# Four graph network layers over 2500 nodes and 80000 edges

A Trainium2 kernel in raw Bass, and a series of changes to it. Each change is traced through the code, then its result is given.

The kernel runs eleven phases in turn, each ended by clearing its semaphores and by `nc.all_engine_barrier()`. Node features stay in `k.xs` and edge sums in `k.agg`, both [128, 20, 257] with one column block per window of 128 nodes. The edge phases walk 644 steps: rows are gathered by DMA, a one-hot matrix is made on VectorE, TensorE reduces by matmul into PSUM, and the sum is added into `k.agg`. `nodes_ball` walks the 20 windows on VectorE, TensorE and ScalarE, with two-slot scratch buffers `junk`, `part`, `uT`, `turn` and `prod` chosen by `w % 2`. Within a phase, order between engines comes from counted semaphores; the Trainium skill, page "PSUM — Partial Sum Buffer", states that the ScalarE and VectorE queues are strict FIFO, that matmuls complete in program order, and that an increment on an engine instruction fires at its completion.

## The inputs

The reference program's inputs, by name, type and shape:

~~~text
x: float32 [2500, 256]
src: int32 [80000]
dst: int32 [80000]
edge_attr_384: float32 [80000, 384]
edge_attr_64: float32 [80000, 64]
edge_weight: float32 [80000]
L0_gnn_W_l: float32 [256, 256]
L0_gnn_W_r: float32 [256, 256]
L0_gnn_b_r: float32 [256]
L1_gnn_W_edge: float32 [256, 384]
L1_gnn_b_edge: float32 [256]
L1_gnn_W_node: float32 [256, 256]
L1_gnn_b_node: float32 [256]
L1_gnn_base_weight: float32 [256, 256]
L1_gnn_spline_weight: float32 [256, 256, 7]
L1_gnn_spline_scaler: float32 [256, 256]
L2_gnn_weight: float32 [256, 256]
L2_gnn_bias: float32 [256]
L3_gnn_W1: float32 [320, 256]
L3_gnn_b1: float32 [256]
L3_gnn_W2: float32 [256, 256]
L3_gnn_b2: float32 [256]
L3_gnn_Wg: float32 [320, 256]
L3_gnn_bg: float32 [256]
L3_gnn_gamma: float32 [256]
L3_gnn_beta: float32 [256]
~~~

## The kernel

This version passes the check below. Parts that the changes do not touch are left out, as marked.

~~~python
from contextlib import ExitStack
import concourse.bass as bass
from concourse import mybir
FP32 = mybir.dt.float32
BF16 = mybir.dt.bfloat16
I32 = mybir.dt.int32
ALU = mybir.AluOpType
ACT = mybir.ActivationFunctionType
P = 128
N = 2500
E = 80000
D = 256
DC = D // P
DE1 = 384
KC1 = DE1 // P
DE3 = 64
W = -(-N // P)
TAIL = N - (W - 1) * P
T = E // P
STEPS = T + W - 1
SC = -(-STEPS // P)
SP_ = SC * P
AW = D + 1
LN_EPS = 1e-5
NB = 7
def rounds(eng, n):
    yield 0
    with eng.Fori(1, n) as i:
        yield i
def wait(eng, sem, value):
    if not isinstance(value, int) or value > 0:
        eng.wait_ge(sem, value)
class Chain:
    def __init__(self, eng, sem):
        self.eng, self.sem, self.n, self.r = eng, sem, 0, 0
    def __call__(self, ins):
        ins.then_inc(self.sem, 1)
        self.n += 1
        self.eng.wait_ge(self.sem, self.r + self.n)
    def loop(self, count, per):
        base = self.n
        with self.eng.Fori(0, count) as i:
            self.r, self.n = i * per + base, 0
            yield i
            assert self.n == per, self.n
        self.r, self.n = 0, base + count * per
class Parts:
    pass
def at(t, i, width=None):
    cols = slice(None) if width is None else slice(0, width)
    if isinstance(i, int):
        return t[:, i, cols]
    return t[:, bass.DynSlice(i, 1), cols].rearrange("p o f -> p (o f)")
def col(t, i):
    return t[:, bass.DynSlice(i, 1)]
def setup(nc, k, sb, ps, sem, dram):
    k.iota = sb("iota", [P, P], FP32)
    k.ident = sb("ident", [P, P], FP32)
    k.ones = sb("ones", [P, P], FP32)
    k.xs = sb("xs", [P, W, AW], FP32)
    k.stats = sb("stats", [P, W, 6], FP32)
    k.agg = sb("agg", [P, W, AW], FP32)
    k.src_t = sb("src_t", [P, SP_], I32)
    k.dst_t = sb("dst_t", [P, SP_], I32)
    k.rel_t = sb("rel_t", [P, SP_], FP32)
    k.ew_t = sb("ew_t", [P, SP_], FP32)
    k.tile_row = sb("tile_row", [1, SP_], I32)
    k.win_row = sb("win_row", [1, SP_], I32)
# ... lines 69 to 77 left out
    k.b13 = sb("b13", [P, 2 * D], FP32)
    weights = [(k.wl, k.wl_t), (k.wr, k.wr_t), (k.wn, k.wn_t), (k.we, k.we_t), (k.wbase, k.base_t), (k.scaler, k.scaler_t),
               (k.w2l, k.w2l_t), (k.w2, k.w2_in), (k.w13[:, :, 0:D], k.w1[0:D, :]), (k.w13[:, :, D:2 * D], k.wg[0:D, :])]
    biases = [(k.br[:, :], k.b_r), (k.bn[:, :], k.b_node), (k.be[:, :], k.b_edge), (k.bias2[:, :], k.l2_bias), (k.b2[:, :], k.b2_in),
              (k.gamma[:, :], k.gamma_in), (k.beta[:, :], k.beta_in), (k.b13[:, 0:D], k.b1), (k.b13[:, D:2 * D], k.bg)]
    QT = T // (T // 5)
    TP = T // QT
    ctx = ExitStack()
    def tmp(name, shape, dt):
        return ctx.enter_context(nc.sbuf_tensor(name, shape, dt))
    with ctx:
# ... lines 89 to 105 left out
        pcount = ctx.enter_context(nc.psum_tensor("pcount", [P, 2, 512], FP32))
        ptile = ctx.enter_context(nc.psum_tensor("ptile", [P, SC], FP32))
        ptr = ctx.enter_context(nc.psum_tensor("ptr", [P, 4, P], FP32))
# ... lines 109 to 120 left out
        with nc.Block() as block:
            @block.sync
            def _(sp):
                sp.dma_start(dst_tiles[:, :, :], k.dst.rearrange("(p q e) -> p q e", q=QT, e=P)).then_inc(dst_loaded, 16)
                sp.dma_start(k.xs[:, 0:W - 1, 0:D], k.x[0:(W - 1) * P, :].rearrange("(w p) f -> p w f", p=P)).then_inc(loaded, 16)
                sp.wait_ge(xs_zero, 1)
                sp.dma_start(k.xs[0:TAIL, W - 1, 0:D], k.x[(W - 1) * P:N, :]).then_inc(loaded, 16)
                n = 2
                for dst, src in weights:
                    sp.dma_start(dst[:, :, :], src.rearrange("(c p) o -> p c o", p=P)).then_inc(loaded, 16)
                    n += 1
                for kk in range(NB):
                    sp.dma_start(k.wsp[:, kk, :, :], k.spline_t[kk].rearrange("(c p) o -> p c o", p=P)).then_inc(loaded, 16)
                    n += 1
                for dst, src in ((k.w1b, k.w1[D:D + DE3, :]), (k.wgb, k.wg[D:D + DE3, :])):
                    sp.dma_start(dst, src).then_inc(loaded, 16)
                    n += 1
                for dst, src in biases:
                    sp.dma_start(dst, src[None, :].broadcast_to([P, D])).then_inc(loaded, 16)
                    n += 1
                sp.wait_ge(loaded, 16 * n)
            @block.gpsimd
            def _(pool):
                nc.gpsimd.iota(k.iota[:, :], [[1, P]], base=0, channel_multiplier=0, allow_small_or_imprecise_dtypes=True).then_inc(iotas, 1)
                nc.gpsimd.iota(part[:, :], [[1, 1]], base=0, channel_multiplier=1, allow_small_or_imprecise_dtypes=True).then_inc(iotas, 1)
                nc.gpsimd.iota(tile_id[:, :], [[1, QT]], base=0, channel_multiplier=QT, allow_small_or_imprecise_dtypes=True).then_inc(iotas, 1)
                nc.gpsimd.iota(step_row[:, :], [[1, SP_]], base=0, channel_multiplier=0, allow_small_or_imprecise_dtypes=True).then_inc(iotas, 1)
# ... lines 148 to 216 left out
def set_indices(nc, act, n_rounds, slots, idx, table, idx_set, used):
    for i in rounds(act, n_rounds):
        for j in range(slots):
            wait(act, used, i * slots + j + 1 - slots)
            nc.scalar.activation(idx[:, j:j + 1], col(table, i * slots + j), ACT.Copy).then_inc(idx_set, 1)
def gather(nc, pool, n_rounds, slots, idx, idx_set, issued, rows, table, gathered):
    for i in rounds(pool, n_rounds):
        for j in range(slots):
            pool.wait_ge(idx_set, i * slots + j + 1)
            pool.sem_inc(issued, 1)
            nc.gpsimd.indirect_dma_start(rows[:, j, :], None, table, bass.IndirectOffsetOnAxis(idx[:, j:j + 1], 0)
                                         ).then_inc(gathered[j], 16)
def edges_mean(nc, k, sb, ps, sem):
    R = 7
    LAG = 3
    ROUNDS = STEPS // R
    ctx = ExitStack()
    with ctx:
        rows = ctx.enter_context(nc.sbuf_tensor("l0_rows", [P, R, AW], FP32))
        hot = ctx.enter_context(nc.sbuf_tensor("l0_hot", [P, R, P], FP32))
        idx = ctx.enter_context(nc.sbuf_tensor("l0_idx", [P, R], I32))
        seg = [ctx.enter_context(nc.psum_tensor(f"l0_seg{j}", [P, 512], FP32)) for j in range(R)]
# ... lines 239 to 245 left out
        with nc.Block() as block:
            @block.gpsimd
            def _(pool):
                pool.wait_ge(ones_set, 1)
                gather(nc, pool, ROUNDS, R, idx, idx_set, issued, rows[:, :, 0:D], k.x, gathered)
            @block.scalar
            def _(act):
                set_indices(nc, act, ROUNDS, R, idx, k.src_t, idx_set, summed)
            @block.vector
            def _(dve):
                nc.vector.memset(rows[:, :, D:AW], 1.0).then_inc(ones_set, 1)
                def add(s, j):
                    dve.wait_ge(summed, s + 1)
                    wait(dve, added, s)
                    w = dve.value_load(k.win_row[0:1, bass.DynSlice(s, 1)], min_val=0, max_val=W - 1)
                    nc.vector.tensor_tensor(at(k.agg, w), at(k.agg, w), seg[j][:, 0:AW], ALU.add).then_inc(added, 1)
                for i in rounds(dve, ROUNDS):
                    for j in range(R):
# ... lines 264 to 271 left out
            def _(pe):
                for i in rounds(pe, ROUNDS):
                    for j in range(R):
                        s = i * R + j
                        wait(pe, added, s + 1 - R)
                        pe.wait_ge(hot_ready, s + 1)
                        pe.wait_ge(gathered[j], 16 * i + 16)
                        nc.tensor.matmul(seg[j][:, 0:AW], hot[:, j, :], rows[:, j, :], start=True, stop=True).then_inc(summed, 1)
def nodes_mean(nc, k, sb, ps, sem):
    ctx = ExitStack()
    with ctx:
        def tmp(name, shape, dt=FP32):
            return ctx.enter_context(nc.sbuf_tensor(name, shape, dt))
# ... lines 285 to 287 left out
        turn = ctx.enter_context(nc.psum_tensor("n0_turn", [P, 4, P], FP32))
        prod = ctx.enter_context(nc.psum_tensor("n0_prod", [P, 512], FP32))
# ... lines 290 to 292 left out
        with nc.Block() as block:
            @block.vector
            def _(dve):
                link = Chain(dve, ch)
                link(nc.vector.tensor_scalar(rc[:, :], k.agg[:, :, D], 1.0, None, ALU.max))
                link(nc.vector.reciprocal(rc[:, :], rc[:, :]))
                for w in link.loop(W, 3):
                    nc.vector.tensor_scalar(mean[:, :], at(k.agg, w, D), col(rc, w), None, ALU.mult).then_inc(mean_ready, 1)
                    dve.wait_ge(multiplied, w + 1)
                    link(nc.vector.tensor_tensor(at(k.xs, w, D), at(k.xs, w, D), prod[:, 0:D], ALU.add))
                    link(nc.vector.tensor_tensor(at(k.xs, w, D), at(k.xs, w, D), k.br[:, :], ALU.add))
                    link(nc.vector.bn_stats(at(k.stats, w), at(k.xs, w, D)))
                link(nc.vector.memset(k.agg[:, :, :], 0.0))
# ... lines 306 to 321 left out
            def _(pool):
                for w in rounds(pool, W):
                    wait(pool, turned, w)
                    nc.gpsimd.tensor_copy(row[:, :], at(k.xs, w, D)).then_inc(brought, 1)
            @block.scalar
            def _(act):
                with act.Fori(0, W) as w:
                    act.wait_ge(turned, w + 1)
                    nc.scalar.activation(opT[:, :, :], turn[:, :, :], ACT.Copy).then_inc(copied, 1)
        layernorm(nc, k, sem, "n0", k.wn, k.bn, D, k.h)
def layernorm(nc, k, sem, tag, weight, bias, width, table):
    ctx = ExitStack()
    with ctx:
        def tmp(name, shape, dt=FP32):
            return ctx.enter_context(nc.sbuf_tensor(tag + name, shape, dt))
# ... lines 337 to 341 left out
            def _(act):
                act.wait_ge(ch, 2)
                nc.scalar.activation(rstd[:, :], rstd[:, :], ACT.Sqrt).then_inc(rooted, 1)
# ... lines 345 to 358 left out
def project(nc, k, sem, tag, weight, bias, width, table):
    ctx = ExitStack()
    with ctx:
        def tmp(name, shape, dt=FP32):
            return ctx.enter_context(nc.sbuf_tensor(tag + name, shape, dt))
# ... lines 364 to 366 left out
        turn = [ctx.enter_context(nc.psum_tensor(f"{tag}_lturn{b}", [P, DC, P], FP32)) for b in range(2)]
        prod = [ctx.enter_context(nc.psum_tensor(f"{tag}_lprod{b}", [P, 512], FP32)) for b in range(2)]
# ... lines 369 to 372 left out
            def _(act):
                with act.Fori(0, W // 2) as i:
                    for b in range(2):
                        act.wait_ge(turned, i * 2 + b + 1)
                        nc.scalar.activation(opT[:, b, :, :], turn[b][:, :, :], ACT.Copy).then_inc(copied, 1)
            @block.vector
            def _(dve):
                with dve.Fori(0, W // 2) as i:
                    for b in range(2):
                        w = i * 2 + b
                        dve.wait_ge(multiplied, w + 1)
                        nc.vector.tensor_tensor(at(made, w), prod[b][:, 0:width], bias[:, 0:width], ALU.add).then_inc(added, 1)
            @block.gpsimd
            def _(pool):
                for i in rounds(pool, W // 2):
                    for b in range(2):
                        w = i * 2 + b
                        wait(pool, turned, w - 1)
                        nc.gpsimd.tensor_copy(row[:, b, :], at(k.xs, w, D)).then_inc(brought, 1)
# ... lines 392 to 407 left out
            def _(sp):
                sp.wait_ge(added, W)
                sp.dma_start(table.rearrange("(w p) f -> p w f", p=P), made[:, :, :]).then_inc(stored, 16)
                sp.wait_ge(stored, 16)
def accumulate(nc, k, dve, s, seg, width, summed, added):
    dve.wait_ge(summed, s + 1)
    wait(dve, added, s)
    w = dve.value_load(k.win_row[0:1, bass.DynSlice(s, 1)], min_val=0, max_val=W - 1)
    nc.vector.tensor_tensor(at(k.agg, w, width), at(k.agg, w, width), seg[:, 0:width], ALU.add).then_inc(added, 1)
def edges_spline(nc, k, sb, ps, sem):
    R = 4
    LAG = 3
    ROUNDS = STEPS // R
    ctx = ExitStack()
    with ctx:
        def tmp(name, shape, dt=FP32):
            return ctx.enter_context(nc.sbuf_tensor(name, shape, dt))
# ... lines 425 to 430 left out
        prod = [ctx.enter_context(nc.psum_tensor(f"l1_prod{j}", [P, 512], FP32)) for j in range(R)]
        seg = [ctx.enter_context(nc.psum_tensor(f"l1_seg{j}", [P, 512], FP32)) for j in range(R)]
# ... lines 433 to 436 left out
        with nc.Block() as block:
# ... lines 438 to 447 left out
            def _(pool):
                gather(nc, pool, ROUNDS, R, idx, idx_set, issued, rows, k.h, gathered)
            @block.scalar
            def _(act):
                set_indices(nc, act, ROUNDS, R, idx, k.src_t, idx_set, msg_ready)
            @block.vector
            def _(dve):
                def message(s, j):
                    dve.wait_ge(multiplied, s + 1)
                    nc.vector.tensor_tensor(edge[:, j, :], prod[j][:, 0:D], k.be[:, :], ALU.add).then_inc(biased, 1)
                    dve.wait_ge(gathered[j], (s - j) // R * 16 + 16 if isinstance(s, int) else (s - j) * (16 // R) + 16)
                    dve.wait_ge(biased, s + 1)
                    nc.vector.tensor_tensor(msg[:, j, :], edge[:, j, :], rows[:, j, :], ALU.mult).then_inc(msg_ready, 1)
# ... lines 461 to 472 left out
                def segment(s, j):
                    pe.wait_ge(msg_ready, s + 1)
                    pe.wait_ge(hot_ready, s + 1)
                    nc.tensor.matmul(seg[j][:, 0:D], hot[:, j, :], msg[:, j, :], start=True, stop=True).then_inc(summed, 1)
# ... lines 477 to 489 left out
def nodes_spline(nc, k, sb, ps, sem):
    ctx = ExitStack()
    with ctx:
        def tmp(name, shape, dt=FP32):
            return ctx.enter_context(nc.sbuf_tensor(name, shape, dt))
# ... lines 495 to 503 left out
        turn = [ctx.enter_context(nc.psum_tensor(f"n1_turn{b}", [P, D], FP32)) for b in range(2)]
        prod = [ctx.enter_context(nc.psum_tensor(f"n1_prod{b}", [P, 512], FP32)) for b in range(2)]
# ... lines 506 to 509 left out
        with nc.Block() as block:
            @block.gpsimd
            def _(pool):
                for i in rounds(pool, W // 2):
                    for b in range(2):
                        w = i * 2 + b
                        wait(pool, turned, w - 1)
                        nc.gpsimd.tensor_copy(row[:, b, :], at(k.agg, w, D)).then_inc(brought, 1)
            @block.scalar
            def _(act):
# ... lines 520 to 541 left out
                def take(w, b):
                    dve.wait_ge(multiplied, w + 1)
                    nc.vector.tensor_tensor(at(k.xs, w, D), at(k.xs, w, D), prod[b][:, 0:D], ALU.add).then_inc(xs_in, 1)
                    dve.wait_ge(xs_in, w + 1)
                    nc.vector.bn_stats(at(k.stats, w), at(k.xs, w, D))
# ... lines 547 to 566 left out
                def turn_rows(w, b):
                    pe.wait_ge(brought, w + 1)
                    wait(pe, silu_in, w - 1)
                    wait(pe, dist_in, w - 1)
                    for c in range(DC):
                        last = nc.tensor.transpose(turn[b][:, c * P:(c + 1) * P], row[:, b, c * P:(c + 1) * P], k.ident[:, :])
                    last.then_inc(turned, 1)
# ... lines 574 to 594 left out
MIN_NORM = 1e-15
BALL_EPS = 1e-5
Z_MAX = 1.0 - 1e-7
ROOT_MIN = 2.0 ** -60
class Linked:
    def __init__(self, eng, sem, per):
        self.eng, self.sem, self.per = eng, sem, per
    def start(self, h):
        self.base, self.n = h * self.per, 0
    def __call__(self, ins):
        ins.then_inc(self.sem, 1)
        self.n += 1
        assert self.n <= self.per
        self.eng.wait_ge(self.sem, self.base + self.n)
def norms(nc, k, sem):
    normed, stored = sem("x2_normed"), sem("x2_stored")
    with nc.sbuf_tensor("x2_junk", [P, 2, D], FP32) as junk, nc.Block() as block:
        @block.scalar
        def _(act):
            for w in range(W):
                wait(act, normed, w - 1)
                nc.scalar.activation(junk[:, w % 2, :], k.xs[:, w, 0:D], ACT.Square, accum_out=k.xs[:, w, D:AW]).then_inc(normed, 1)
        @block.sync
        def _(sp):
            sp.wait_ge(normed, W)
            sp.dma_start(k.x2_table.rearrange("(w p) f -> p w f", p=P), k.xs[:, :, :]).then_inc(stored, 16)
            sp.wait_ge(stored, 16)
def edges_ball(nc, k, sb, ps, sem):
    H = 7
    R = 2 * H
    ROUNDS = STEPS // R
    LAG = H + 2
    ctx = ExitStack()
    with ctx:
        def tmp(name, shape, dt=FP32):
            return ctx.enter_context(nc.sbuf_tensor(name, shape, dt))
# ... lines 631 to 639 left out
        turn = [ctx.enter_context(nc.psum_tensor(f"l2_turn{j}", [P, 512], FP32)) for j in range(2)]
        base = [ctx.enter_context(nc.psum_tensor(f"l2_base{j}", [P, 512], FP32)) for j in range(2)]
        seg = [ctx.enter_context(nc.psum_tensor(f"l2_seg{j}", [P, 512], FP32)) for j in range(2)]
# ... lines 643 to 647 left out
        def ticks(eng):
            for i in rounds(eng, ROUNDS):
                for b in range(2):
                    for j in range(H):
                        yield i * R + b * H + j, i, b, j
        with nc.Block() as block:
# ... lines 654 to 664 left out
            def _(act):
                def copy_hot(s, slot):
                    act.wait_ge(turned, s + 1)
                    wait(act, expanded, s - 1)
                    nc.scalar.activation(hotT[:, slot % 2, :], turn[slot % 2][:, 0:P], ACT.Copy).then_inc(hotT_in, 1)
                def scale_rows(s, h, slot):
                    b, j = slot // H, slot % H
                    act.wait_ge(factors_in, h + 1)
                    wait(act, summed, s - 1)
                    nc.scalar.activation(scaled[:, slot % 2, :], rows[:, slot, 0:D], ACT.Copy, scale=fsrc[:, b, j:j + 1]).then_inc(scaled_in, 1)
                def roots(h, b):
                    act.wait_ge(squared, h + 1)
                    nc.scalar.activation(root[:, b, :], q[:, b, :], ACT.Ln).then_inc(logq_in, 1)
                    act.wait_ge(logq_in, h + 1)
                    nc.scalar.activation(root[:, b, :], root[:, b, :], ACT.Exp, scale=0.5).then_inc(root_in, 1)
                def logs(h, b):
                    act.wait_ge(z_in, h + 1)
                    nc.scalar.activation(la[:, b, :], z[:, b, :], ACT.Ln, bias=1.0, scale=1.0)
                    nc.scalar.activation(lb[:, b, :], z[:, b, :], ACT.Ln, bias=1.0, scale=-1.0).then_inc(logs_in, 1)
                copy_hot(0, 0)
                copy_hot(1, 1)
                for s, i, b, j in ticks(act):
# ... lines 687 to 689 left out
                    if not isinstance(i, int) or s >= LAG:
                        scale_rows(s - LAG, h - 1 if j >= 2 else h - 2, (slot - LAG) % R)
                    if j == H - 1:
                        roots(h, b)
# ... lines 694 to 697 left out
                    scale_rows(s, s // H, s % R)
            @block.vector
            def _(dve):
                A, B, C = Linked(dve, cha, 9), Linked(dve, chb, 5), Linked(dve, chc, 7)
                V = nc.vector
                def one_hot(s, slot):
                    wait(dve, summed, s + 1 - R)
                    V.tensor_scalar(hot[:, slot, :], k.iota[:, :], col(k.rel_t, s), None, ALU.is_equal).then_inc(hot_ready, 1)
                def inner(s, i, slot):
                    b, j = slot // H, slot % H
                    dve.wait_ge(gathered[slot], i * 16 + 16)
                    dve.wait_ge(expanded, s + 1)
                    wait(dve, dotted, s - 1)
                    V.tensor_tensor_reduce(out=junk[:, slot % 2, :], in0=rows[:, slot, 0:D], in1=base[slot % 2][:, 0:D], scale=1.0, scalar=0.0,
                                           op0=ALU.mult, op1=ALU.add, accum_out=dot[:, b, j:j + 1])
                    V.tensor_copy(dst2[:, b, j:j + 1], base[slot % 2][:, D:AW]).then_inc(dotted, 1)
                def before_root(h, b):
                    A.start(h)
                    src2 = rows[:, b * H:(b + 1) * H, D]
                    dve.wait_ge(dotted, h * H + H)
                    A(V.scalar_tensor_tensor(gap[:, b, :], dot[:, b, :], -2.0, src2, ALU.mult, ALU.add))
                    A(V.tensor_tensor(prod2[:, b, :], dst2[:, b, :], src2, ALU.mult))
                    A(V.tensor_tensor(q[:, b, :], gap[:, b, :], dst2[:, b, :], ALU.add))
                    A(V.scalar_tensor_tensor(den[:, b, :], dot[:, b, :], -2.0, prod2[:, b, :], ALU.mult, ALU.add))
                    A(V.tensor_scalar(q[:, b, :], q[:, b, :], 0.0, None, ALU.max))
# ... lines 723 to 768 left out
            def _(pe):
                def turn_hot(s, slot):
                    pe.wait_ge(hot_ready, s + 1)
                    wait(pe, hotT_in, s - 1)
                    nc.tensor.transpose(turn[slot % 2][:, 0:P], hot[:, slot, :], k.ident[:, :]).then_inc(turned, 1)
                def expand(s, slot):
                    w = pe.value_load(k.win_row[0:1, bass.DynSlice(s, 1)], min_val=0, max_val=W - 1)
                    pe.wait_ge(hotT_in, s + 1)
                    wait(pe, dotted, s - 1)
                    nc.tensor.matmul(base[slot % 2][:, 0:AW], hotT[:, slot % 2, :], at(k.xs, w), start=True, stop=True).then_inc(expanded, 1)
                def segment(s, slot):
                    b, j = slot // H, slot % H
                    pe.wait_ge(scaled_in, s + 1)
                    wait(pe, added, s - 1)
                    nc.tensor.matmul(seg[slot % 2][:, 0:D], hot[:, slot, :], scaled[:, slot % 2, :], start=True, stop=True)
                    nc.tensor.matmul(seg[slot % 2][:, D:AW], hot[:, slot, :], fdst[:, b, j:j + 1], start=True, stop=True).then_inc(summed, 1)
# ... lines 785 to 795 left out
def nodes_ball(nc, k, sb, ps, sem):
    ctx = ExitStack()
    with ctx:
        def tmp(name, shape, dt=FP32):
            return ctx.enter_context(nc.sbuf_tensor(name, shape, dt))
# ... lines 801 to 805 left out
        S = {n: tmp("n2_" + n, [P, W]) for n in (
# ... lines 807 to 809 left out
        turn = [ctx.enter_context(nc.psum_tensor(f"n2_turn{b}", [P, D], FP32)) for b in range(2)]
        prod = [ctx.enter_context(nc.psum_tensor(f"n2_prod{b}", [P, 512], FP32)) for b in range(2)]
# ... lines 812 to 814 left out
        def v(name):
            return S[name][:, :]
        with nc.Block() as block:
            @block.vector
            def _(dve):
                link = Chain(dve, ch)
                V = nc.vector
                def tt(out, a, b, op):
                    link(V.tensor_tensor(v(out), v(a), v(b), op))
                def ts(out, a, s1, s2, op0, op1=None):
                    link(V.tensor_scalar(v(out), v(a), s1, s2, op0, op1) if op1 is not None else V.tensor_scalar(v(out), v(a), s1, None, op0))
                def rec(out, a):
                    link(V.reciprocal(v(out), v(a)))
                def by_scalar(n):
                    dve.sem_inc(args_ready, 1)
                    dve.wait_ge(function_in, n)
                def artanh2(out, a, n):
                    ts("z", a, Z_MAX, None, ALU.min)
                    by_scalar(n)
                    tt(out, "la", "lb", ALU.subtract)
                x2 = k.xs[:, :, D]
                for w in range(W):
                    V.scalar_tensor_tensor(k.agg[:, w, 0:D], k.xs[:, w, 0:D], k.agg[:, w, D:AW], k.agg[:, w, 0:D], ALU.mult, ALU.subtract
                                           ).then_inc(combined, 1)
                    dve.wait_ge(combined, w + 1)
                    wait(dve, part_in, w - 1)
                    V.tensor_tensor_reduce(out=part[:, w % 2, :], in0=k.xs[:, w, 0:D], in1=k.agg[:, w, 0:D], scale=1.0, scalar=0.0,
                                           op0=ALU.mult, op1=ALU.add, accum_out=S["xm"][:, w:w + 1]).then_inc(part_in, 1)
                link(V.tensor_scalar(v("il"), x2, -1.0, 1.0, ALU.mult, ALU.add))
                link(V.tensor_copy(v("t2"), v("il")))
# ... lines 845 to 848 left out
                ts("il", "il", 2.0, None, ALU.mult)
                dve.wait_ge(s2_in, W)
                by_scalar(1)
                tt("un", "un", "il", ALU.mult)
# ... lines 853 to 870 left out
                for w in range(W):
                    V.tensor_scalar(part[:, w % 2, :], k.agg[:, w, 0:D], S["c2"][:, w:w + 1], None, ALU.mult).then_inc(combined, 1)
                    dve.wait_ge(combined, W + w + 1)
                    V.scalar_tensor_tensor(k.agg[:, w, 0:D], k.xs[:, w, 0:D], S["c1"][:, w:w + 1], part[:, w % 2, :], ALU.mult, ALU.subtract
                                           ).then_inc(u_in, 1)
                link(V.tensor_tensor_reduce(out=part[:, 0, :], in0=k.bias2[:, :], in1=k.bias2[:, :], scale=1.0, scalar=0.0,
                                            op0=ALU.mult, op1=ALU.add, accum_out=bs["n2"][:, :]))
                by_scalar(3)
                link(V.tensor_scalar(bs["n"][:, :], bs["n"][:, :], MIN_NORM, None, ALU.max))
                by_scalar(4)
                link(V.reciprocal(bs["n"][:, :], bs["n"][:, :]))
                link(V.tensor_tensor(bs["t"][:, :], bs["t"][:, :], bs["n"][:, :], ALU.mult))
                link(V.tensor_scalar(bball[:, :], k.bias2[:, :], bs["t"][:, 0:1], None, ALU.mult))
                link(V.tensor_tensor(bs["y2"][:, :], bs["t"][:, :], bs["t"][:, :], ALU.mult))
                link(V.tensor_tensor(bs["y2"][:, :], bs["y2"][:, :], bs["n2"][:, :], ALU.mult))
                for w in range(W):
                    dve.wait_ge(mx_in, w + 1)
                    dve.wait_ge(part_in, W + w - 1)
                    V.tensor_tensor_reduce(out=part[:, w % 2, :], in0=mx[:, w, :], in1=bball[:, :], scale=1.0, scalar=0.0,
                                           op0=ALU.mult, op1=ALU.add, accum_out=S["mb"][:, w:w + 1]).then_inc(part_in, 1)
                dve.wait_ge(part_in, 2 * W)
                by_scalar(5)
                ts("xn", "xn", MIN_NORM, None, ALU.max)
                ts("mxn", "mxn", MIN_NORM, None, ALU.max)
                artanh2("f", "xn", 6)
                rec("xn", "xn")
                tt("f", "f", "xn", ALU.mult)
                tt("f", "f", "mxn", ALU.mult)
                by_scalar(7)
                rec("mxn", "mxn")
                tt("f", "f", "mxn", ALU.mult)
                tt("xn2", "f", "f", ALU.mult)
                tt("xn2", "xn2", "mxn2", ALU.mult)
                tt("xy", "f", "mb", ALU.mult)
                ts("xy", "xy", 2.0, 1.0, ALU.mult, ALU.add)
                link(V.scalar_tensor_tensor(v("den"), v("xn2"), bs["y2"][:, 0:1], v("xy"), ALU.mult, ALU.add))
                ts("den", "den", MIN_NORM, None, ALU.max)
                rec("den", "den")
                link(V.scalar_tensor_tensor(v("d1"), v("xy"), bs["y2"][:, 0:1], v("f"), ALU.add, ALU.mult))
                tt("d1", "d1", "den", ALU.mult)
                ts("d2", "xn2", -1.0, 1.0, ALU.mult, ALU.add)
                tt("d2", "d2", "den", ALU.mult)
                for w in range(W):
                    V.tensor_scalar(part[:, w % 2, :], bball[:, :], S["d2"][:, w:w + 1], None, ALU.mult).then_inc(combined, 1)
                    dve.wait_ge(combined, 2 * W + w + 1)
                    V.scalar_tensor_tensor(mx[:, w, :], mx[:, w, :], S["d1"][:, w:w + 1], part[:, w % 2, :], ALU.mult, ALU.add).then_inc(h_in, 1)
                dve.wait_ge(r2_in, W)
                by_scalar(8)
# ... lines 919 to 933 left out
                for w in range(W):
                    V.scalar_tensor_tensor(k.xs[:, w, 0:D], k.agg[:, w, 0:D], S["e"][:, w:w + 1], k.xs[:, w, 0:D], ALU.mult, ALU.add).then_inc(combined, 1)
                    dve.wait_ge(combined, 3 * W + w + 1)
                    last = V.bn_stats(k.stats[:, w, :], k.xs[:, w, 0:D])
# ... lines 938 to 940 left out
            def _(pe):
                for w in range(W):
# ... lines 943 to 945 left out
                    for c in range(DC):
                        last = nc.tensor.transpose(turn[b][:, c * P:(c + 1) * P], k.agg[:, w, c * P:(c + 1) * P], k.ident[:, :])
                    last.then_inc(turned, 1)
                    pe.wait_ge(uT_in, w + 1)
                    wait(pe, mx_in, w - 1)
                    for c in range(DC):
                        last = nc.tensor.matmul(prod[b][:, 0:D], uT[:, b, c * P:(c + 1) * P], k.w2l[:, c, :], start=(c == 0), stop=(c == DC - 1))
                    last.then_inc(multiplied, 1)
            @block.scalar
            def _(act):
                function = nc.scalar.activation
                def square_sum(w, row, name):
                    return function(junk[:, w % 2, :], row, ACT.Square, accum_out=S[name][:, w:w + 1])
                for w in range(W):
                    act.wait_ge(combined, w + 1)
                    wait(act, s2_in, w - 1)
                    square_sum(w, k.agg[:, w, 0:D], "s2").then_inc(s2_in, 1)
                act.wait_ge(args_ready, 1)
                function(v("un"), v("s2"), ACT.Sqrt).then_inc(function_in, 1)
                act.wait_ge(args_ready, 2)
                function(v("q"), v("r"), ACT.Tanh, scale=0.5).then_inc(function_in, 1)
                for w in range(W):
                    act.wait_ge(u_in, w + 1)
                    act.wait_ge(mx_in, w) if w else act.wait_ge(s2_in, W)
                    square_sum(w, k.agg[:, w, 0:D], "xn2").then_inc(xn2_in, 1)
                    act.wait_ge(turned, w + 1)
                    wait(act, multiplied, w - 1)
                    function(uT[:, w % 2, :], turn[w % 2][:, :], ACT.Copy).then_inc(uT_in, 1)
                    act.wait_ge(multiplied, w + 1)
                    function(mx[:, w, :], prod[w % 2][:, 0:D], ACT.Copy)
                    act.wait_ge(xn2_in, w + 1)
                    square_sum(w, prod[w % 2][:, 0:D], "mxn2").then_inc(mx_in, 1)
                act.wait_ge(args_ready, 3)
                function(bs["n"][:, :], bs["n2"][:, :], ACT.Sqrt).then_inc(function_in, 1)
                act.wait_ge(args_ready, 4)
                function(bs["t"][:, :], bs["n"][:, :], ACT.Tanh).then_inc(function_in, 1)
                act.wait_ge(args_ready, 5)
                function(v("xn"), v("xn2"), ACT.Sqrt)
                function(v("mxn"), v("mxn2"), ACT.Sqrt).then_inc(function_in, 1)
                act.wait_ge(args_ready, 6)
                function(v("la"), v("z"), ACT.Ln, bias=1.0, scale=1.0)
                function(v("lb"), v("z"), ACT.Ln, bias=1.0, scale=-1.0).then_inc(function_in, 1)
                act.wait_ge(args_ready, 7)
                function(v("f"), v("f"), ACT.Tanh, scale=0.5).then_inc(function_in, 1)
                for w in range(W):
                    act.wait_ge(h_in, w + 1)
                    wait(act, hn2_in, w - 1)
                    square_sum(w, mx[:, w, :], "hn2").then_inc(hn2_in, 1)
                    function(k.agg[:, w, 0:D], mx[:, w, :], ACT.Relu).then_inc(relu_in, 1)
                for w in range(W):
                    act.wait_ge(relu_in, w + 1)
                    wait(act, r2_in, w - 1) if w else act.wait_ge(hn2_in, W)
                    square_sum(w, k.agg[:, w, 0:D], "r2").then_inc(r2_in, 1)
                act.wait_ge(args_ready, 8)
                function(v("xn"), v("hn2"), ACT.Sqrt)
                function(v("sr"), v("r2"), ACT.Sqrt).then_inc(function_in, 1)
                act.wait_ge(args_ready, 9)
                function(v("la"), v("z"), ACT.Ln, bias=1.0, scale=1.0)
                function(v("lb"), v("z"), ACT.Ln, bias=1.0, scale=-1.0).then_inc(function_in, 1)
                act.wait_ge(args_ready, 10)
                function(v("e"), v("mxn"), ACT.Tanh).then_inc(function_in, 1)
    layernorm(nc, k, sem, "n2", k.w13, k.b13, 2 * D, k.p_table)
def edges_gate(nc, k, sb, ps, sem):
    R = 4
    LAG = 3
    ROUNDS = STEPS // R
    ctx = ExitStack()
    with ctx:
        def tmp(name, shape, dt=FP32):
            return ctx.enter_context(nc.sbuf_tensor(name, shape, dt))
# ... lines 1016 to 1024 left out
        p_hid, p_gate, p_core, seg = ([ctx.enter_context(nc.psum_tensor(f"l3_p{n}{j}", [P, 512], FP32)) for j in range(2)] for n in range(4))
# ... lines 1026 to 1030 left out
        with nc.Block() as block:
            @block.sync
            def _(sp):
                for i in rounds(sp, ROUNDS):
                    for j in range(R):
                        s = i * R + j
                        wait(sp, gate_made, s + 1 - R)
                        t = sp.value_load(k.tile_row[0:1, bass.DynSlice(s, 1)], min_val=0, max_val=T - 1)
                        sp.dma_start(attr[:, j, :], k.ea3[bass.DynSlice(t, 1), :, :].rearrange("o p e -> (o p) e")).then_inc(attr_in[j], 16)
            @block.gpsimd
            def _(pool):
# ... lines 1042 to 1062 left out
            def _(dve):
                V = nc.vector
                def take_core(s, b):
                    dve.wait_ge(core_made, s + 1)
                    V.tensor_tensor(core[:, b, :], p_core[b][:, 0:D], k.b2[:, :], ALU.add).then_inc(core_in, 1)
                def message(s, b):
                    dve.wait_ge(core_in, s + 1)
                    dve.wait_ge(gate_in, s + 1)
                    wait(dve, summed, s - 1)
                    V.tensor_tensor(msg[:, b, :], core[:, b, :], gate[:, b, :], ALU.mult).then_inc(msg_ready, 1)
# ... lines 1073 to 1106 left out
                def times_w2(s, b):
                    pe.wait_ge(hid_in, s + 1)
                    wait(pe, core_in, s - 1)
                    for c in range(DC):
                        last = mm(p_core[b][:, 0:D], hidT[:, b, c * P:(c + 1) * P], k.w2[:, c, :], start=(c == 0), stop=(c == DC - 1))
                    last.then_inc(core_made, 1)
                def segment(s, j):
                    b = j % 2
                    pe.wait_ge(msg_ready, s + 1)
                    wait(pe, added, s - 1)
                    mm(seg[b][:, 0:D], hot[:, j, :], msg[:, b, :], start=True, stop=True).then_inc(summed, 1)
# ... lines 1118 to 1128 left out
def nodes_gate(nc, k, sb, ps, sem):
    ctx = ExitStack()
    with ctx:
        mv = ctx.enter_context(nc.sbuf_tensor("n3a_mv", [P, W, 2], FP32))
        rstd = ctx.enter_context(nc.sbuf_tensor("n3a_rstd", [P, W], FP32))
        ch, var_in, root_in = (sem("n3_" + n) for n in ("ch", "var_in", "root_in"))
        with nc.Block() as block:
            @block.scalar
            def _(act):
                act.wait_ge(var_in, 1)
                nc.scalar.activation(rstd[:, :], rstd[:, :], ACT.Sqrt).then_inc(root_in, 1)
            @block.vector
            def _(dve):
                V = nc.vector
                link = Chain(dve, ch)
                for w in link.loop(W, 1):
                    link(V.tensor_tensor(at(k.agg, w, D), at(k.agg, w, D), at(k.xs, w, D), ALU.add))
                    V.bn_stats(at(k.stats, w), at(k.agg, w, D))
                link(V.memset(rstd[:, :], LN_EPS))
                for w in range(W):
# ... lines 1149 to 1153 left out
                for w in link.loop(W, 4):
                    link(V.tensor_scalar(at(k.agg, w, D), at(k.agg, w, D), mv[:, bass.DynSlice(w, 1), 0], col(rstd, w), ALU.subtract, ALU.mult))
                    link(V.tensor_tensor(at(k.agg, w, D), at(k.agg, w, D), k.gamma[:, :], ALU.mult))
                    link(V.tensor_tensor(at(k.agg, w, D), at(k.agg, w, D), k.beta[:, :], ALU.add))
                    link(V.tensor_tensor(at(k.xs, w, D), at(k.xs, w, D), at(k.agg, w, D), ALU.add))
                    V.bn_stats(at(k.stats, w), at(k.xs, w, D))
    layernorm(nc, k, sem, "n3", None, None, 0, None)
def finish(nc, k, sem, src):
    out_stored = sem("out_stored")
    with nc.Block() as block:
        @block.sync
        def _(sp):
            sp.dma_start(k.out[0:(W - 1) * P, :].rearrange("(w p) f -> p w f", p=P), src[:, 0:W - 1, 0:D]).then_inc(out_stored, 16)
            sp.dma_start(k.out[(W - 1) * P:N, :], src[0:TAIL, W - 1, 0:D]).then_inc(out_stored, 16)
            sp.wait_ge(out_stored, 32)
def gnn_kernel(nc, args, out):
    k = Parts()
    for name, ap in args.items():
        setattr_free(k, name, ap)
    k.out = out
    ctx = ExitStack()
    with ctx:
        def sb(name, shape, dt):
            return ctx.enter_context(nc.sbuf_tensor(name, shape, dt))
        def ps(name, shape, dt):
            return ctx.enter_context(nc.psum_tensor(name, shape, dt))
        live = []
        def sem(name):
            live.append(nc.alloc_semaphore(name))
            return live[-1]
        def phase(build, *more):
            build(nc, k, *more)
            nc.clear_and_free_semaphores(live)
            nc.all_engine_barrier()
            live.clear()
        k.h = nc.dram_tensor("h_table", (W * P, D), FP32).ap()
        k.x2_table = nc.dram_tensor("x2_table", (W * P, AW), FP32).ap()
        k.p_table = nc.dram_tensor("p_table", (W * P, 2 * D), FP32).ap()
        phase(setup, sb, ps, sem, None)
        phase(edges_mean, sb, ps, sem)
        phase(nodes_mean, sb, ps, sem)
        phase(edges_spline, sb, ps, sem)
        phase(nodes_spline, sb, ps, sem)
        phase(norms, sem)
        phase(edges_ball, sb, ps, sem)
        phase(nodes_ball, sb, ps, sem)
        phase(edges_gate, sb, ps, sem)
        phase(nodes_gate, sb, ps, sem)
        phase(finish, sem, k.xs)
def setattr_free(k, name, ap):
    k.__dict__[name] = ap
def kernel(x, src, dst, edge_attr_384, edge_attr_64, edge_weight, L0_gnn_W_l, L0_gnn_W_r, L0_gnn_b_r, L1_gnn_W_edge,
           L1_gnn_b_edge, L1_gnn_W_node, L1_gnn_b_node, L1_gnn_base_weight, L1_gnn_spline_weight, L1_gnn_spline_scaler,
           L2_gnn_weight, L2_gnn_bias, L3_gnn_W1, L3_gnn_b1, L3_gnn_W2, L3_gnn_b2, L3_gnn_Wg, L3_gnn_bg, L3_gnn_gamma,
           L3_gnn_beta):
    import numpy as np
    import concourse.bacc as bacc
    from concourse.bass_utils import run_bass_kernel_spmd
    ins = {
        "x": x, "src": src, "dst": dst, "edge_weight": edge_weight,
        "wl_t": np.asarray(L0_gnn_W_l).T, "wr_t": np.asarray(L0_gnn_W_r).T, "b_r": L0_gnn_b_r,
        "wn_t": np.asarray(L1_gnn_W_node).T, "b_node": L1_gnn_b_node, "we_t": np.asarray(L1_gnn_W_edge).T, "b_edge": L1_gnn_b_edge,
        "ea1": np.asarray(edge_attr_384).reshape(T, P, KC1, P).transpose(0, 3, 2, 1),
        "base_t": np.asarray(L1_gnn_base_weight).T, "scaler_t": np.asarray(L1_gnn_spline_scaler).T,
        "spline_t": np.asarray(L1_gnn_spline_weight).transpose(2, 1, 0),
        "w2l_t": np.asarray(L2_gnn_weight).T, "l2_bias": L2_gnn_bias,
        "ea3": np.asarray(edge_attr_64).reshape(T, P, DE3).transpose(0, 2, 1),
        "w1": L3_gnn_W1, "b1": L3_gnn_b1, "w2_in": L3_gnn_W2, "b2_in": L3_gnn_b2, "wg": L3_gnn_Wg, "bg": L3_gnn_bg,
        "gamma_in": L3_gnn_gamma, "beta_in": L3_gnn_beta,
    }
    nc = bacc.Bacc("TRN2", target_bir_lowering=False, num_devices=1)
    arrays, args = {}, {}
    for name, a in ins.items():
        a = np.ascontiguousarray(a)
        arrays[f"in_{name}"] = a
        args[name] = nc.dram_tensor(f"in_{name}", a.shape, mybir.dt.from_np(a.dtype), kind="ExternalInput").ap()
    out = nc.dram_tensor("out_0", (N, D), FP32, kind="ExternalOutput").ap()
    gnn_kernel(nc, args, out)
    r = run_bass_kernel_spmd(nc, [arrays], core_ids=[0])
    return r.results[0]["out_0"]
~~~

## The check

Each version is built for the chip and then run in the instruction-level simulator with its race detector on. The run must end, and the outputs must be finite and agree with the reference within bounds. A version can fail by a data race (a PSUM bank conflict among them), a semaphore race, a deadlock, NaN or inf, wrong values, a read of memory that it has not written, or a refusal by the build. The simulator fills memory that was never written with NaN and refuses most reads of bytes that still belong to an earlier tile.

## Change 1, to the kernel above

~~~diff
--- before.py
+++ after.py
@@ -966,14 +966,12 @@
                 function(v("q"), v("r"), ACT.Tanh, scale=0.5).then_inc(function_in, 1)
                 for w in range(W):
                     act.wait_ge(u_in, w + 1)
-                    act.wait_ge(mx_in, w) if w else act.wait_ge(s2_in, W)
-                    square_sum(w, k.agg[:, w, 0:D], "xn2").then_inc(xn2_in, 1)
+                    square_sum(w, k.agg[:, w, 0:D], "xn2")
                     act.wait_ge(turned, w + 1)
                     wait(act, multiplied, w - 1)
                     function(uT[:, w % 2, :], turn[w % 2][:, :], ACT.Copy).then_inc(uT_in, 1)
                     act.wait_ge(multiplied, w + 1)
                     function(mx[:, w, :], prod[w % 2][:, 0:D], ACT.Copy)
-                    act.wait_ge(xn2_in, w + 1)
                     square_sum(w, prod[w % 2][:, 0:D], "mxn2").then_inc(mx_in, 1)
                 act.wait_ge(args_ready, 3)
                 function(bs["n"][:, :], bs["n2"][:, :], ACT.Sqrt).then_inc(function_in, 1)
~~~

The change drops every wait and increment of `xn2_in` from the `u_in` loop of `nodes_ball`, and the wait on `mx_in` or `s2_in` before its first `square_sum`. Two things are to be checked: whether the "xn2" write of `junk[:, w % 2, :]` follows completion of that slot's earlier writes, and whether the "mxn2" write follows completion of the "xn2" write in its pass.

For pass w of 2 or more, the earlier writers of `junk[:, w % 2, :]` are the two `square_sum` calls of pass w - 2. In pass w - 1 the kept `act.wait_ge(multiplied, w + 1)` asks for a count of w. The matmul that gives it stands behind `pe.wait_ge(uT_in, w + 1)`, which in that pass asks `uT_in` for w. The `uT` copy that raises it is queued behind both calls of pass w - 2, and ScalarE is strict FIFO, so both writes have ended. For passes 0 and 1 the earlier writers are the "s2" calls of windows 18 and 19. `act.wait_ge(u_in, w + 1)` is met by a DVE instruction that follows `dve.wait_ge(s2_in, W)`, a count of 20, so these have ended too.

Within pass w, "xn2" is queued ahead of the `uT` copy. A `multiplied` count of w + 1 needs `uT_in` at w + 1, hence that copy and "xn2" complete. The "mxn2" write follows. After pass 19 all 20 columns of `S["xn2"]` are complete before the `ACT.Sqrt` reads them.

Verdict: it passes the check.

Result: the version passed the check.

## Change 2, to the kernel above

~~~diff
--- before.py
+++ after.py
@@ -707,7 +707,6 @@
                     b, j = slot // H, slot % H
                     dve.wait_ge(gathered[slot], i * 16 + 16)
                     dve.wait_ge(expanded, s + 1)
-                    wait(dve, dotted, s - 1)
                     V.tensor_tensor_reduce(out=junk[:, slot % 2, :], in0=rows[:, slot, 0:D], in1=base[slot % 2][:, 0:D], scale=1.0, scalar=0.0,
                                            op0=ALU.mult, op1=ALU.add, accum_out=dot[:, b, j:j + 1])
                     V.tensor_copy(dst2[:, b, j:j + 1], base[slot % 2][:, D:AW]).then_inc(dotted, 1)
~~~

The change removes the wait on `dotted` from `inner` in `edges_ball`, leaving its waits on `gathered[slot]` and `expanded`. Two things are to be checked: whether `expanded` at `s + 1` implies, through the waits in `expand`, that `dotted` has reached `s - 1`, and whether the earlier write of `junk[:, slot % 2, :]` has completed before `tensor_tensor_reduce` writes it again.

`expand` on TensorE runs `wait(pe, dotted, s - 1)` and then issues the matmul that carries `.then_inc(expanded, 1)`. Matmuls complete in program order, so `expanded` at s + 1 means that the matmul of step s has completed, and that its wait on `dotted` was passed before. The removed line asked for the same semaphore and the same value, s - 1. `dve.wait_ge(expanded, s + 1)` therefore carries that condition.

R is 14, an even number, so slot parity is step parity, and `junk[:, slot % 2, :]` at step s was last written by `tensor_tensor_reduce` of step s - 2. In `inner` that reduction stands ahead of the `tensor_copy` with `.then_inc(dotted, 1)`. VectorE is strict FIFO, so count s - 1, raised by the copy of step s - 2, also covers its reduction. At s = 2 the count is 1, from step 0; at steps 0 and 1 the value is not positive and no earlier step has used the slot. The second write of each slot follows the first one's completion.

Verdict: it passes the check.

Result: the version passed the check.

## Change 3, to the kernel above

~~~diff
--- before.py
+++ after.py
@@ -885,10 +885,9 @@
                 link(V.tensor_tensor(bs["y2"][:, :], bs["y2"][:, :], bs["n2"][:, :], ALU.mult))
                 for w in range(W):
                     dve.wait_ge(mx_in, w + 1)
-                    dve.wait_ge(part_in, W + w - 1)
-                    V.tensor_tensor_reduce(out=part[:, w % 2, :], in0=mx[:, w, :], in1=bball[:, :], scale=1.0, scalar=0.0,
-                                           op0=ALU.mult, op1=ALU.add, accum_out=S["mb"][:, w:w + 1]).then_inc(part_in, 1)
-                dve.wait_ge(part_in, 2 * W)
+                    last = V.tensor_tensor_reduce(out=part[:, w % 2, :], in0=mx[:, w, :], in1=bball[:, :], scale=1.0, scalar=0.0,
+                                                  op0=ALU.mult, op1=ALU.add, accum_out=S["mb"][:, w:w + 1])
+                link(last)
                 by_scalar(5)
                 ts("xn", "xn", MIN_NORM, None, ALU.max)
                 ts("mxn", "mxn", MIN_NORM, None, ALU.max)
~~~

The change removes the `part_in` waits and increment from the "mb" loop of `nodes_ball` and passes only the last reduction to `link`. Two things are to be checked: whether each write of `part[:, w % 2, :]` is ordered after earlier accesses of that slot, and whether `link(last)` ensures that all W columns of `S["mb"]` are written before "mb" is read.

Before the loop, `link` on the `bias2` reduction and on the later `bs` operations waits for each to complete, so every earlier use of `part` has ended when w = 0 and w = 1 write slots 0 and 1. At w = 2 the reduction writes slot 0 again. Between the reduction of w = 0 and this one the only waits are `dve.wait_ge(mx_in, w + 1)`, for counts of 2 and 3. ScalarE raises `mx_in` after `u_in`, `turned` and `multiplied`, and no link of that path waits for the "mb" reduction of w = 0. No semaphore tells VectorE that its write of slot 0 at w = 0 has ended. The race detector takes order from waits, so two writes of `part[:, 0, :]` are unordered.

At the second place, `link(last)` puts an increment of `ch` on the reduction of w = 19 and waits for it. VectorE is strict FIFO, so columns 0 to 18 of `S["mb"]` have ended too, before "xy" reads them.

The fault is the slot reuse at w = 2. The results do not depend on this order, since `part` is only discarded output in this loop, but the check counts a data race.

Verdict: it fails with a data race.

Result: the version failed with a data race.

~~~text
RaceCondition: Single-core race (core 0)
WRITE(n2_part) without proper synchronization with prior op WRITE(n2_part) which is DVE instruction #9837, but this WRITE is only synchronized with DVE instructions through #9836.
Prior Instruction I-5369 : DVE TENSOR_TENSOR_REDUCE wait:S[n2_mx_in]>=1 out=[dt.float32@n2_part_set:[[512, 128], [1, 256]], dt.float32@n2_mb_set:[[20, 128], [1, 1]]] in=[dt.float32@n2_mx_set:[[5120, 128], [1, 256]], dt.float32@n2_bball_set:[[256, 128], [1, 256]], 0, 1] isa_opcode=174 verify=True op_name=TENSOR_TENSOR_REDUCE rd1_en=True subdim=0 shape=CustomDveShape.TTSS imm2=0.0 row=1 perf_max=0 stateful=False 
[cut]
~~~

## Change 4, to the kernel above

~~~diff
--- before.py
+++ after.py
@@ -973,7 +973,6 @@
                     function(uT[:, w % 2, :], turn[w % 2][:, :], ACT.Copy).then_inc(uT_in, 1)
                     act.wait_ge(multiplied, w + 1)
                     function(mx[:, w, :], prod[w % 2][:, 0:D], ACT.Copy)
-                    act.wait_ge(xn2_in, w + 1)
                     square_sum(w, prod[w % 2][:, 0:D], "mxn2").then_inc(mx_in, 1)
                 act.wait_ge(args_ready, 3)
                 function(bs["n"][:, :], bs["n2"][:, :], ACT.Sqrt).then_inc(function_in, 1)
~~~

The change removes the wait on `xn2_in` before the "mxn2" `square_sum` in `nodes_ball`, keeping the increment on the "xn2" one. Two things are to be checked: whether the wait on `multiplied` at `w + 1` implies that the "xn2" write of `junk[:, w % 2, :]` has completed, and whether `S["xn2"]` is complete before the `ACT.Sqrt` that follows `args_ready` at 5 reads it.

In pass w ScalarE issues the "xn2" `square_sum`, then the copy into `uT[:, w % 2, :]` with `.then_inc(uT_in, 1)`, then `act.wait_ge(multiplied, w + 1)`. On TensorE the matmul that raises `multiplied` to w + 1 stands behind `pe.wait_ge(uT_in, w + 1)`. So that count needs w + 1 completed copies. The Trainium skill, page "PSUM — Partial Sum Buffer", calls the ScalarE queue strict FIFO and has an engine-attached increment fire at completion. The "xn2" call is ahead of the copy, so its write of `junk[:, w % 2, :]` has ended before "mxn2" writes the same slot.

`S["xn2"]` has 20 columns, one per pass. ScalarE reaches `act.wait_ge(args_ready, 5)` only after pass 19, where it waited for `multiplied` at 20. That needs `uT_in` at 20, whose last increment comes from a copy behind the "xn2" call of window 19 and, in the same queue, behind the 19 before it. All 20 columns are written before `function(v("xn"), v("xn2"), ACT.Sqrt)` reads them.

Verdict: it passes the check.

Result: the version passed the check.
